# A change to a kernel

A Trainium2 kernel in raw Bass. Each change is traced through the code before it is run; then its result is given, and at the end why.

## The inputs

The reference program's inputs, by name, type and shape:

~~~text
x: float32 [16, 64, 256]
ctx_2048: float32 [16, 64, 256]
mask_BxSxS2_ff0: float32 [16, 64, 64]
g_xattn: float32 [2]
g_ffn: float32 [2]
L0_xattn_Wq: float32 [256, 256]
L0_xattn_bq: float32 [256]
L0_xattn_Wk: float32 [256, 256]
L0_xattn_bk: float32 [256]
L0_xattn_Wv: float32 [256, 256]
L0_xattn_bv: float32 [256]
L0_ffn_w_gate: float32 [1024, 256]
L0_ffn_w_up: float32 [1024, 256]
L0_ffn_w_down: float32 [256, 1024]
L0_ffn_ln_weight: float32 [1024]
L1_xattn_ln_w: float32 [256]
L1_xattn_ln_b: float32 [256]
L1_xattn_wq: float32 [2048, 256]
L1_xattn_wq_scale: float32 []
L1_xattn_q_in_scale: float32 [256]
L1_xattn_wqx: float32 [2048, 256]
L1_xattn_wqx_scale: float32 []
L1_xattn_qx_in_scale: float32 [256]
L1_xattn_wk: float32 [1024, 256]
L1_xattn_wk_scale: float32 []
L1_xattn_k_in_scale: float32 [256]
L1_xattn_wv: float32 [1024, 256]
L1_xattn_wv_scale: float32 []
L1_xattn_v_in_scale: float32 [256]
L1_xattn_w_kv_x: float32 [2048, 256]
L1_xattn_qln_w: float32 [128]
L1_xattn_qln_b: float32 [128]
L1_xattn_kln_w: float32 [128]
L1_xattn_kln_b: float32 [128]
L1_xattn_qxln_w: float32 [128]
L1_xattn_qxln_b: float32 [128]
L1_xattn_kxln_w: float32 [128]
L1_xattn_kxln_b: float32 [128]
L1_xattn_wproj: float32 [256, 4096]
L1_xattn_proj_w_scale: float32 []
L1_xattn_proj_in_scale: float32 []
L1_xattn_proj_smooth: float32 [4096]
L1_ffn_W1: float32 [7, 256, 256]
L1_ffn_Wg: float32 [7, 256, 256]
L1_ffn_W2: float32 [7, 256, 256]
L1_ffn_Ws1: float32 [256, 256]
L1_ffn_Wsg: float32 [256, 256]
L1_ffn_Ws2: float32 [256, 256]
L1_ffn_gate_w: float32 [256, 7]
L1_ffn_gate_b: float32 [7]
L1_ffn_biases: float32 [7]
~~~

## The kernel

This version passes the check below. Parts that the changes do not touch are left out, as marked.

~~~python
from contextlib import ExitStack, contextmanager
import concourse.bass as bass
from concourse import mybir
F32 = mybir.dt.float32
F32R = mybir.dt.float32r
BF16 = mybir.dt.bfloat16
U16 = mybir.dt.uint16
ALU = mybir.AluOpType
ACT = mybir.ActivationFunctionType
AX = mybir.AxisListType
P = 128
BATCH, SEQ, E = 16, 64, 256
TOK = BATCH * SEQ
TILES = TOK // P
KT = E // P
ST = 4
GROUPS = TILES // ST
INNER = 1024
HEADS, KV, D = 16, 8, 128
# ... lines 20 to 38 left out
def flamingo_program(nc, t):
    ctx = ExitStack()
    with ctx:
        def sb(name, shape, dt=F32):
            return ctx.enter_context(nc.sbuf_tensor(name, shape, dt))
        k = {
# ... lines 45 to 51 left out
            "inv": sb("inv", [P, 4 * KT]),
        }
        with ExitStack() as right, ExitStack() as left:
# ... lines 55 to 58 left out
            freed = (2, 3, 5, 6)
            ctx_out = OutputWeights(nc, "x", *([w[i][:].rearrange("p c (h f) -> p (c h) f", f=E) for i in freed] for w in (slots.hi, slots.lo)),
                                    [slots.lo_at[i] for i in freed], HEADS * D, range(4))
            k["kvx"] = nc.dram_tensor("kvx_rows", (TILES, P, 2 * KV * D), F32, kind="Internal").ap()
            k["wx"] = nc.dram_tensor("wx_parts", (3, 2, P, KT, Slots.CH), F32, kind="Internal").ap()
            k["xq"] = right.enter_context(nc.sbuf_tensor("xq_all", [P, 4, KT, TOK], BF16, side="right"))
            k["xq_at"] = nc.sbuf_top
            front(nc, t, k, own, slots)
            grouped_attention(nc, t, k, slots, own, ctx, own_out, ctx_out)
class Slots:
    CH = 512
    COUNT = 9
    def __init__(self, nc, c):
        def each(name, n, shape):
            tensors = [c.enter_context(nc.sbuf_tensor(f"{name}{i}", shape, F32R)) for i in range(n)]
            return tensors, [nc.sbuf_base - (n - i) * KT * self.CH * 4 for i in range(n)]
        self.hi, self.hi_at = each("w_hi", self.COUNT, [P, KT, self.CH])
        self.lo, self.lo_at = each("w_lo", self.COUNT, [P, KT, self.CH])
        self.p_hi, self.p_hi_at = each("p_hi", 4, [P, 4, E])
        self.p_lo, self.p_lo_at = each("p_lo", 4, [P, 4, E])
class PassWeights:
    CH = 512
    def __init__(self, nc, c, k, slots, kinds, places, cross):
        self.nc, self.k, self.cross, self.kinds = nc, k, cross, kinds
        L = self.L = "x" if cross else "c"
        def sb(name, shape, dt=F32):
            return c.enter_context(nc.sbuf_tensor(f"{L}_{name}", shape, dt))
# ... lines 86 to 91 left out
    def semaphores(self, take):
        L = self.L
# ... lines 94 to 112 left out
    def load(self, sp, t, n):
        kind, i = self.kinds[n]
        source = {"q": "L1_wqxT" if self.cross else "L1_wqT", "k": "L1_wkT", "v": "L1_wvT"}[kind]
        sp.dma_start(self.raw[n][:], t[source][:, i * self.CH:(i + 1) * self.CH].rearrange("(c p) f -> p c f", p=P)).then_inc(self.loaded[n], 16)
    def scale(self, dve):
        V = self.nc.vector
# ... lines 119 to 122 left out
        V.reciprocal(self.ismooth[:], self.smooth[:]).then_inc(self.scales, 1)
# ... lines 124 to 127 left out
    def mean(self, dve, n):
        V, s = self.nc.vector, self.sums[:, n, :]
        dve.wait_ge(self.loaded[n], 16)
        V.tensor_reduce(s, self.raw[n][:].rearrange("p c (h d) -> p (c h) d", d=D), AX.X, ALU.add).then_inc(self.sum_done, 1)
        dve.wait_ge(self.sum_done, self.centred_count(n))
        V.tensor_scalar(s, s, 1.0 / D, None, ALU.mult).then_inc(self.mean_done, 1)
    def centre(self, pool, n):
        pool.wait_ge(self.mean_done, self.centred_count(n))
        heads = self.raw[n][:].rearrange("p c (h d) -> p (c h) d", d=D)
        self.nc.gpsimd.tensor_tensor(heads, heads, bcast(self.sums[:, n, :], 2, D), ALU.subtract).then_inc(self.centred, 1)
    def high(self, act, n):
# ... lines 139 to 144 left out
        for c_ in range(KT):
            last = self.nc.scalar.activation(self.hi[n][:, c_, :], self.raw[n][:, c_, :], ACT.Copy, scale=self.sc[:, "qkv".index(kind), c_:c_ + 1])
        last.then_inc(self.hi_done, 1)
    def low(self, dve, n, earlier=False):
        if not earlier:
            dve.wait_ge(self.hi_done, n + 1)
        for c_ in range(KT):
            last = self.nc.vector.scalar_tensor_tensor(self.lo[n][:, c_, :], self.raw[n][:, c_, :], self.sc[:, "qkv".index(self.kinds[n][0]), c_:c_ + 1],
                                                       self.hi[n][:, c_, :].bitcast(F32), ALU.mult, ALU.subtract)
        last.then_inc(self.lo_done, 1)
class OutputWeights:
    CH = 512
# ... lines 157 to 162 left out
    def load(self, sp, t, i):
        at = self.first + i * self.CH
        sp.dma_start(self.raw[i][:], t["L1_wprojT"][at:at + self.CH, :].rearrange("(h d) f -> d h f", d=D)).then_inc(self.loaded[i], 16)
    def high(self, act, i):
        act.wait_ge(self.loaded[i], 16)
        self.nc.scalar.activation(self.hi[i], self.raw[i][:], ACT.Copy).then_inc(self.hi_done, 1)
    def low(self, pool, i):
        pool.wait_ge(self.hi_done, self.order.index(i) + 1)
        self.nc.gpsimd.tensor_tensor(self.lo[i], self.raw[i][:], self.hi[i].bitcast(F32), ALU.subtract).then_inc(self.lo_done, 1)
class Experts:
# ... lines 173 to 176 left out
    def __init__(self, nc, c, take, k, slots, qkT_at, banks, outputs):
        self.nc, self.k = nc, k
        def sb(name, shape, dt=F32):
            return c.enter_context(nc.sbuf_tensor("m_" + name, shape, dt))
# ... lines 181 to 190 left out
        self.xn, self.xnT = over("xn", [P, 2, E], xq_at + 8 * KB), over("xnT", [P, 2, KT, P], xq_at + 10 * KB)
# ... lines 192 to 232 left out
    def high(self, act, i):
        e, m = divmod(i, 3)
        act.wait_ge(self.raw_loaded[i % self.RING], 16 * (i // self.RING + 1))
        if e >= self.SETS:
            act.wait_ge(self.q["y_done"], 2 * (self.last_unit(e - self.SETS) + 1))
        self.nc.scalar.activation(self.w_hi[e % self.SETS][m][:], self.raw[i % self.RING][:], ACT.Copy).then_inc(self.q["w_hi_done"], 1)
    def low(self, pool, i):
        e, m = divmod(i, 3)
        pool.wait_ge(self.q["w_hi_done"], i + 1)
        self.nc.gpsimd.tensor_tensor(self.w_lo[e % self.SETS][m][:], self.raw[i % self.RING][:], self.w_hi[e % self.SETS][m][:].bitcast(F32),
                                     ALU.subtract).then_inc(self.q["w_lo_done"], 1)
    def moments(self, dve, j):
        V, q, u = self.nc.vector, self.q, j % 2
# ... lines 246 to 258 left out
    def normalise(self, dve, j):
        u = j % 2
        dve.wait_ge(self.q["rs_done"], j + 1)
        if j >= 2:
            dve.wait_ge(self.q["turned"], j - 1)
        self.nc.vector.tensor_scalar(self.xn[:, u, :], self.k["x"][:, j, :], self.mv[:, u, 0:1], self.rs[:, u:u + 1],
                                     ALU.subtract, ALU.mult).then_inc(self.q["normed"], 1)
    def turn(self, pe, j, bank):
        pe.wait_ge(self.q["normed"], j + 1)
        if j > 0:
            pe.wait_ge(self.q["lg_done"], j)
        for c_ in range(KT):
            last = self.nc.tensor.transpose(bank[:, c_ * P:(c_ + 1) * P], self.xn[:, j % 2, c_ * P:(c_ + 1) * P], self.k["ident"][:])
        last.then_inc(self.q["turned"], 1)
    def keep(self, act, j, bank):
        act.wait_ge(self.q["turned"], j + 1)
# ... lines 275 to 277 left out
        turned = bank[:, 0:E].rearrange("p (c n) -> p c n", c=KT)
        self.nc.scalar.activation(self.xnT[:, j % 2], turned, ACT.Copy).then_inc(self.q["xnT_done"], 1)
        self.nc.scalar.activation(self.xT_hi[:, :, j * P:(j + 1) * P], turned, ACT.Copy).then_inc(self.q["xhi_done"], 1)
    def rest(self, pool, j):
        pool.wait_ge(self.q["xhi_done"], j + 1)
        for c_ in range(KT):
# ... lines 284 to 290 left out
        for c_ in range(KT):
            last = self.nc.tensor.matmul(bank[:, E:E + self.X], self.xnT[:, j % 2, c_, :], self.gw[:, c_, :], start=c_ == 0, stop=c_ == KT - 1)
        last.then_inc(self.q["logits_done"], 1)
    def keep_logits(self, dve, j, bank):
# ... lines 295 to 298 left out
        self.nc.vector.tensor_tensor(self.lg[:, j, :], bank[:, E:E + self.X], self.gb[:], ALU.add).then_inc(self.q["lg_done"], 1)
    def less_max(self, dve, s):
        V, q, r = self.nc.vector, self.q, slice(s * ST, (s + 1) * ST)
        dve.wait_ge(q["lg_done"], (s + 1) * ST)
        V.tensor_reduce(self.mx[:, r], self.lg[:, r, :], AX.X, ALU.max).then_inc(q["mx_done"], 1)
        dve.wait_ge(q["mx_done"], s + 1)
        V.tensor_tensor(self.lg[:, r, :], self.lg[:, r, :], bcast(self.mx[:, r], 2, self.X), ALU.subtract).then_inc(q["sub_done"], 1)
    def exponent(self, act, s):
        r = slice(s * ST, (s + 1) * ST)
        act.wait_ge(self.q["sub_done"], s + 1)
        self.nc.scalar.activation(self.lg[:, r, :], self.lg[:, r, :], ACT.Exp).then_inc(self.q["exp_done"], 1)
    def route(self, dve, s):
        V, q, X, r = self.nc.vector, self.q, self.X, slice(s * ST, (s + 1) * ST)
# ... lines 312 to 315 left out
        V.reciprocal(sm, sm).then_inc(q["rec_done"], 1)
# ... lines 317 to 338 left out
        V.reciprocal(sm, sm).then_inc(q["wr_done"], 1)
# ... lines 340 to 360 left out
        for c_ in range(KT):
# ... lines 362 to 392 left out
    def hidden(self, dve, n, f):
        dve.wait_ge(self.q["silu_done"], n * KT + f + 1)
        dve.wait_ge(self.q["g_done"], n * KT + f + 1)
        if n > 0:
            dve.wait_ge(self.q["hlo_done"], (n - 1) * KT + f + 1)
        self.nc.vector.tensor_tensor(self.h[:, f, :], self.silu[:, f, :], self.first[f][1][:], ALU.mult).then_inc(self.q["h_done"], 1)
# ... lines 399 to 413 left out
class Norms:
    def __init__(self, nc, c, take, k):
        def sb(name, shape):
            return c.enter_context(nc.sbuf_tensor("ln_" + name, shape, F32))
# ... lines 418 to 423 left out
    def moments(self, dve, n, twice=False):
        V, u = self.nc.vector, n % 2
# ... lines 426 to 433 left out
    def apply(self, dve, n, out):
        dve.wait_ge(self.rstd_done, n + 1)
        for j in range(ST):
            self.nc.vector.tensor_scalar(out(j), self.tile(n, j), self.mv[:, n % 2, j, 0:1], self.rstd[:, n % 2, j:j + 1],
                                         ALU.subtract, ALU.mult).then_inc(self.normed, 1)
    def tile(self, n, j):
        return self.k["x"][:, (n % GROUPS) * ST + j, :]
    def on_pool(self, pool, n):
        pool.wait_ge(self.ve_done, n + 1)
        self.nc.gpsimd.tensor_tensor(self.rstd[:, n % 2, :], self.ve[:, n % 2, :], self.k["half"][:, 0:ST], ALU.pow).then_inc(self.rstd_done, 1)
class Ternary:
    def __init__(self, nc, c, take, k, values, raw, wsum):
        def sb(name, shape, dt=F32):
            return c.enter_context(nc.sbuf_tensor("tern_" + name, shape, dt))
        self.nc, self.k, self.values, self.raw, self.wsum = nc, k, values, raw, wsum
        self.colsum, self.mean, self.inverse = sb("colsum", [P, 3]), sb("mean", [P, 3]), sb("inverse", [P, 3])
# ... lines 450 to 457 left out
    def column_sum(self, act, n):
        act.wait_ge(self.loaded[n], 16)
        self.nc.scalar.activation(self.values[n][:], self.raw[n][:], ACT.Abs, accum_out=self.colsum[:, n:n + 1]).then_inc(self.colsum_done, 1)
# ... lines 461 to 463 left out
    def means(self, dve):
        dve.wait_ge(self.wsum_done, 1)
        self.nc.vector.tensor_scalar(self.mean[:], self.wsum[:, 0:3], 1.0 / (E * INNER), QUANT_EPS, ALU.mult, ALU.max).then_inc(self.mean_done, 1)
        dve.wait_ge(self.mean_done, 1)
        self.nc.vector.reciprocal(self.inverse[:], self.mean[:]).then_inc(self.inverse_done, 1)
    def scale(self, act, n):
        act.wait_ge(self.inverse_done, 1)
        self.nc.scalar.activation(self.raw[n][:], self.raw[n][:], ACT.Identity, scale=self.inverse[:, n:n + 1],
                                  bias=self.k["magic"][:, 0:1]).then_inc(self.scaled, 1)
    def clip(self, dve, n):
        V = self.nc.vector
        dve.wait_ge(self.scaled, n + 1)
        V.tensor_scalar(self.values[n][:], self.raw[n][:], MAGIC, 1.0, ALU.subtract, ALU.min).then_inc(self.clipped, 1)
        dve.wait_ge(self.clipped, n + 1)
        V.tensor_scalar(self.values[n][:], self.values[n][:], -1.0, None, ALU.max).then_inc(self.rounded, 1)
def front(nc, t, k, weights, slots):
    with phase_semaphores(nc) as take, ExitStack() as c:
        FC = INNER // P
        N = ST * P
        W = 4 * KT
        UNITS = GROUPS * W
        def sb(name, shape, dt=F32):
            return c.enter_context(nc.sbuf_tensor("f_" + name, shape, dt))
# ... lines 487 to 498 left out
        xn = sb("xn", [P, GROUPS, ST, E])
# ... lines 500 to 508 left out
        lw, lb, ins, inv = sb("lw", [P, KT]), sb("lb", [P, KT]), sb("ins", [P, W]), k["inv"]
# ... lines 510 to 518 left out
        CH, KC = 512, 2 * KV * D // 512
        ctxT = over("ctxT", [P, KT, TOK], slots.p_hi_at[0])
        kept = over("kept", [P, 4, CH], slots.p_hi_at[2])
        w_ctx = over("w_ctx", [P, KC, KT, CH], slots.p_lo_at[0])
        ctx_sums = sb("ctx_sums", [P, 2, 8])
        k["ctxT"], k["w_ctx"] = ctxT, w_ctx
        PRODUCTS = [(tile, chunk) for chunk in (2, 3, 0) for tile in range(TILES)]
        EARLY = 16
        RING = 8
        yb, kb = over("yb", [P, RING, N], at["h"], BF16), over("kb", [P, 2, N], at["h"] + 8 * KB, BF16)
        big = over("big", [P, 2, N], at["h"] + 10 * KB, BF16)
        k["late"] = over("lnT1", [P, KT, N], at["room"] + 832)
        lnT = [over("lnT0", [P, KT, N], at["xqT"]), k["late"]]
        qn = xn
        bank = [c.enter_context(nc.psum_tensor(f"f_bank{i}", [P, 512], F32)) for i in range(8)]
        tp, qk, vo, scores_at = bank[0:2], bank[2:4], bank[4:6], bank[6]
        gp, up, yp = bank[2:4], bank[4:6], bank[0:2]
        turned = bank[6:8]
        HALF = FC // 2
        tq = [bank[2:4], bank[2:4]]
        ln = Norms(nc, c, take, k)
        tern = Ternary(nc, c, take, k, values, raw, bank[7])
        wg, wu = (w[:].rearrange("p (c f) -> p c f", c=KT) for w in tern.values[:2])
        wd = tern.values[2][:].rearrange("p (c f) -> p c f", c=FC)
        names = ("consts_made", "x_loaded0", "x_loaded1", "qk_loaded", "v_loaded", "gate_loaded", "gate_made", "lnw_loaded", "ln_loaded",
                 "turned", "xnT_done", "qk_done", "qk_kept", "v_done", "v_kept", "sc_done", "masked", "max_done", "sub_done",
# ... lines 545 to 548 left out
                 "ins_done", "qturned", "lnT_done", "over_done", "clipped", "power_done", "lift_done", "big_done",
                 "ctx_loaded", "wctx_loaded0", "wctx_loaded1", "wctx_loaded2", "wctx_loaded3", "csum_done", "cmean_done", "ccentred",
                 "ctx_done", "ctx_kept", "stored0", "stored1", "stored2", "stored3")
# ... lines 552 to 557 left out
        weights.semaphores(take)
        block = c.enter_context(nc.Block())
        @block.sync
        def _(sp):
# ... lines 562 to 566 left out
            for dst, src in ((lw, 'L1_ln_w'), (lb, 'L1_ln_b')):
                sp.dma_start(dst[:], t[src]).then_inc(q['ln_loaded'], 16)
# ... lines 569 to 580 left out
            for n, src in enumerate(('L1_q_in_scale', 'L1_k_in_scale', 'L1_v_in_scale', 'L1_qx_in_scale')):
                sp.dma_start(ins[:, n * KT:(n + 1) * KT], t[src]).then_inc(q['ln_loaded'], 16)
            weights.load(sp, t, 3)
            sp.dma_start(w_ctx[:, 1], t['L1_wkvxT'][:, 1 * CH:2 * CH].rearrange('(c p) f -> p c f', p=P)).then_inc(q[f'wctx_loaded{1}'], 16)
            sp.dma_start(w_ctx[:, 2], t['L1_wkvxT'][:, 2 * CH:3 * CH].rearrange('(c p) f -> p c f', p=P)).then_inc(q[f'wctx_loaded{2}'], 16)
            sp.dma_start(w_ctx[:, 0], t['L1_wkvxT'][:, 0 * CH:1 * CH].rearrange('(c p) f -> p c f', p=P)).then_inc(q[f'wctx_loaded{0}'], 16)
            for n in range(4, len(weights.kinds)):
                weights.load(sp, t, n)
            sp.dma_start(ctxT[:], t['ctxT'].rearrange('(c p) n -> p c n', p=P)).then_inc(q['ctx_loaded'], 16)
            sp.dma_start(w_ctx[:, 3], t['L1_wkvxT'][:, 3 * CH:4 * CH].rearrange('(c p) f -> p c f', p=P)).then_inc(q[f'wctx_loaded{3}'], 16)
            sp.dma_start(lnw[:], t['L0_lnw'].rearrange('(o n) -> o n', o=1).broadcast_to([P, INNER])).then_inc(q['lnw_loaded'], 16)
            for e, (tile, chunk) in enumerate(PRODUCTS):
                sp.wait_ge(q['ctx_kept'], e + 1)
                sp.dma_start(k['kvx'][tile, :, chunk * CH:(chunk + 1) * CH], kept[:, e % 4, :]).then_inc(stored[e % 4], 16)
# ... lines 595 to 599 left out
        def _(pool):
            G = nc.gpsimd
            def weigh(s, j):
                pool.wait_ge(q["ssq_done"], s * ST + j + 1)
                G.tensor_tensor(h[:, s, j, :], h[:, s, j, :], lnw[:], ALU.mult).then_inc(q["hw_done"], 1)
            def centre_context(n):
                pool.wait_ge(q["cmean_done"], n + 1)
                heads = w_ctx[:, n].rearrange("p c (h d) -> p (c h) d", d=D)
                G.tensor_tensor(heads, heads, bcast(ctx_sums[:, n, :], 2, D), ALU.subtract).then_inc(q["ccentred"], 1)
            def rms(s):
                pool.wait_ge(q["ms_done"], s + 1)
                G.tensor_tensor(r[:, s, :], ms[:, s, :], k["half"][:, 0:ST], ALU.pow).then_inc(q["r_done"], 1)
            G.memset(k['half'][:], -0.5).then_inc(q['consts_made'], 1)
# ... lines 613 to 637 stand in the diff
            weigh(1, 1)
            weigh(1, 2)
            weigh(1, 3)
            rms(1)
            centre_context(1)
            ln.on_pool(pool, 4)
            ln.on_pool(pool, 5)
        @block.vector
        def _(dve):
# ... lines 647 to 652 left out
            def less_max(s):
# ... lines 654 to 663 left out
            def divide(s):
# ... lines 665 to 669 left out
                V.reciprocal(rc[:, s], sm[:, s]).then_inc(q["rec_done"], 1)
# ... lines 671 to 673 left out
            def add_attention(s):
# ... lines 675 to 681 left out
            def largest(s):
                dve.wait_ge(ln.normed, (GROUPS + s) * ST + ST)
                V.tensor_reduce(am[:, s], xn[:, s], AX.X, ALU.max, apply_absolute_value=True).then_inc(q["am_done"], 1)
            def token_scales(s):
# ... lines 686 to 688 left out
                V.reciprocal(sx[:, s], am[:, s]).then_inc(q["sx_done"], 1)
            def round_tokens(s):
                dve.wait_ge(q["sx_done"], s + 1)
                for j in range(ST):
                    V.tensor_scalar(xn[:, s, j, :], xn[:, s, j, :], sx[:, s, j:j + 1], MAGIC, ALU.mult, ALU.add).then_inc(q["rnd_done"], 1)
            def product_scales(s):
                dve.wait_ge(q["inv_done"], s + 1)
                dve.wait_ge(tern.mean_done, 1)
                V.tensor_scalar(dg[:, s], am[:, s], tern.mean[:, 0:1], None, ALU.mult).then_inc(q["d_done"], 1)
                V.tensor_scalar(du[:, s], am[:, s], tern.mean[:, 1:2], None, ALU.mult).then_inc(q["d_done"], 1)
            def hidden(s, n):
# ... lines 700 to 705 left out
            def hidden_largest(s, j):
                dve.wait_ge(q["hw_done"], s * ST + j + 1)
                V.tensor_reduce(ah[:, s, j:j + 1], h[:, s, j, :], AX.X, ALU.max, apply_absolute_value=True).then_inc(q["ah_done"], 1)
            def mean_square(s):
                dve.wait_ge(q["ssq_done"], s * ST + ST)
                V.tensor_scalar(ms[:, s], ssq[:, s], 1.0 / INNER, RMS_EPS, ALU.mult, ALU.add).then_inc(q["ms_done"], 1)
            def hidden_scales(s):
# ... lines 713 to 718 left out
                V.reciprocal(hinv[:, s], hm[:, s]).then_inc(q["hinv_done"], 1)
                V.tensor_scalar(od[:, s], hm[:, s], tern.mean[:, 2:3], k["gate"][:, 2:3], ALU.mult, ALU.mult).then_inc(q["hinv_done"], 1)
# ... lines 721 to 726 left out
            def add_ffn(s):
                for j in range(ST):
                    tile, i = k["x"][:, s * ST + j, :], s * ST + j
                    dve.wait_ge(q["y_done"], i + 1)
                    V.scalar_tensor_tensor(tile, yp[i % 2][:, 0:E], od[:, s, j:j + 1], tile, ALU.mult, ALU.add).then_inc(q["ffn_done"], 1)
                dve.wait_ge(q["ffn_done"], s * ST + ST)
            def context_mean(n):
                dve.wait_ge(q[f"wctx_loaded{n}"], 16)
                V.tensor_reduce(ctx_sums[:, n, :], w_ctx[:, n].rearrange("p c (h d) -> p (c h) d", d=D), AX.X, ALU.add).then_inc(q["csum_done"], 1)
                dve.wait_ge(q["csum_done"], n + 1)
                V.tensor_scalar(ctx_sums[:, n, :], ctx_sums[:, n, :], 1.0 / D, None, ALU.mult).then_inc(q["cmean_done"], 1)
            def round_two(u0):
# ... lines 739 to 751 left out
                for u in two:
                    s, w = u // W, u % W
                    dve.wait_ge(q["big_done"], u + 1)
# ... lines 755 to 846 stand in the diff
            round_two(2)
            ln.apply(dve, 5, lambda j: qn[:, 1, j, :])
            round_two(4)
        @block.scalar
        def _(act):
            A = nc.scalar
            def keep_tokens(s):
                act.wait_ge(q["turned"], s + 1)
                for c_ in range(KT):
                    A.activation(anT[:, s, c_, :], tp[c_][:], ACT.Copy).then_inc(q["xnT_done"], 1)
            def keep_qk(s, n):
                dst, bias = ((qT, bq), (kT, bk))[n]
                for f in range(KT):
                    act.wait_ge(q["qk_done"], s * 4 + n * 2 + f + 1)
                    A.activation(dst[:, s, f, :], qk[f][:], ACT.Identity, bias=bias[:, f:f + 1]).then_inc(q["qk_kept"], 1)
            def exponent(s):
                act.wait_ge(q["sub_done"], s + 1)
                for b in range(2):
                    rows = slice(b * SEQ, (b + 1) * SEQ)
                    A.activation(probs[rows, s, :, b * SEQ:(b + 1) * SEQ], s_[rows, s], ACT.Exp).then_inc(q["exp_done"], 1)
# ... lines 867 to 869 left out
            def keep_integers(s):
                for c_ in range(KT):
                    act.wait_ge(q["xturned"], s * KT + c_ + 1)
                    if s == 0 and c_ == 0:
                        act.wait_ge(q["o_done"], GROUPS * 2)
                    A.activation(xqT[:, s, c_, :], turned[c_][:], ACT.Identity, bias=k["unmagic"][:, 0:1]).then_inc(q["xqT_done"], 1)
            def gated(s, n):
# ... lines 877 to 882 left out
                A.activation(silu[:, i % 2, :], gp[i % 2][:], ACT.Silu, scale=dg[:, s, n // 2:n // 2 + 1]).then_inc(q["silu_done"], 1)
            def square(s, j):
                i = s * ST + j
                act.wait_ge(q["h_done"], 2 * i + 2)
                if i > 0:
                    act.wait_ge(q["ssq_done"], i)
                A.activation(junk[:], h[:, s, j, :], ACT.Square, accum_out=ssq[:, s, j:j + 1]).then_inc(q["ssq_done"], 1)
            def keep_hidden(s, j):
# ... lines 891 to 897 left out
            def keep_context(e):
                act.wait_ge(q["ctx_done"], e + 1)
                if e >= 4:
                    act.wait_ge(stored[e % 4], 16 * (e // 4))
                A.activation(kept[:, e % 4, :], context_bank(e)[:], ACT.Copy).then_inc(q["ctx_kept"], 1)
            def weigh_tokens(s):
                act.wait_ge(q["ln_loaded"], 96)
                act.wait_ge(q["qturned"], s + 1)
                for c_ in range(KT):
                    A.activation(lnT[s][:, c_, :], tq[s][c_][:], ACT.Identity, bias=lb[:, c_:c_ + 1],
                                 scale=lw[:, c_:c_ + 1]).then_inc(q["lnT_done"], 1)
            def over_scale(u):
                s, w = u // W, u % W
                act.wait_ge(q["ins_done"], 1)
# ... lines 912 to 915 left out
                A.activation(out, lnT[s][:, w % KT, :], ACT.Copy, scale=inv[:, w:w + 1]).then_inc(q["over_done"], 1)
            act.wait_ge(q['consts_made'], 7)
            keep_tokens(0)
# ... lines 919 to 1013 stand in the diff
        def _(pe):
            T = nc.tensor
            def turn(s):
                if s > 0:
                    pe.wait_ge(q["xnT_done"], s * KT)
                for j in range(ST):
                    pe.wait_ge(ln.normed, s * ST + j + 1)
                    for c_ in range(KT):
                        last = T.transpose(tp[c_][:, j * P:(j + 1) * P], an[:, s, j, c_ * P:(c_ + 1) * P], k["ident"][:])
                last.then_inc(q["turned"], 1)
# ... lines 1024 to 1066 left out
            def turn_integers(s):
                pe.wait_ge(q["rnd_done"], s * ST + ST)
                for c_ in range(KT):
# ... lines 1070 to 1073 left out
                    else:
                        pe.wait_ge(tern.mean_done, 1)
# ... lines 1076 to 1078 left out
            def gate_up(s, n):
# ... lines 1080 to 1082 left out
                if i == 0:
                    pe.wait_ge(tern.rounded, 2)
# ... lines 1085 to 1093 left out
            def turn_hidden(s, j):
# ... lines 1095 to 1105 left out
            def down(s, j):
                i = s * ST + j
                pe.wait_ge(q["hT_done"], 2 * i + 2)
                if i == 0:
                    pe.wait_ge(tern.rounded, 3)
# ... lines 1111 to 1116 left out
            def context(e):
# ... lines 1118 to 1121 left out
                if e % TILES == 0:
                    pe.wait_ge(q[f"wctx_loaded{chunk}"], 16)
                    if chunk < 2:
                        pe.wait_ge(q["ccentred"], chunk + 1)
                if e == EARLY:
                    pe.wait_ge(q["h_done"], GROUPS * 2 * ST)
                elif e >= 2:
                    pe.wait_ge(q["ctx_kept"], e - 1)
# ... lines 1130 to 1135 stand in the diff
                for j in range(ST):
                    pe.wait_ge(ln.normed, (2 * GROUPS + s) * ST + j + 1)
                    for c_ in range(KT):
                        last = T.transpose(tq[s][c_][:, j * P:(j + 1) * P], qn[:, s, j, c_ * P:(c_ + 1) * P], k["ident"][:])
                last.then_inc(q["qturned"], 1)
            pe.wait_ge(q['consts_made'], 7)
# ... lines 1142 to 1149 stand in the diff
            attend(0)
            project_qk(1)
            tern.total(pe)
            scores(1)
            project_v(1)
            turn_probs(1)
            turn_integers(0)
# ... lines 1157 to 1187 stand in the diff
            gate_up(1, 7)
# ... lines 1189 to 1199 stand in the diff
            down(0, 2)
            down(0, 3)
            context(19)
# ... lines 1203 to 1219 stand in the diff
            return c.enter_context(nc.sbuf_tensor(f"g_{name}", shape, dt))
        def ps(name):
            return c.enter_context(nc.psum_tensor(f"g_{name}", [P, 512], F32))
        CH = 512
        NN, NV, NP = 6, 2, 4
        NORMS = 4
# ... lines 1226 to 1232 left out
        kraw = [nc.alloc_sbuf_tensor_at(f"g_kraw{i}", [P, CH], F32, offset=xqc_at + (i * 3 + 1) * KT * P * 4) for i in range(2)]
        stats, eps = sb("stats", [P, NORMS, 2, 6]), sb("eps", [P, 1])
        sb("unused", [P, 983])
        ve, rs, qn = sb("ve", [P, NORMS, 4]), sb("rs", [P, NORMS, 4]), sb("qn", [P, 2, CH])
        ex = sb("ex", [P, 2, CH])
        mx, sm, rc = sb("mx", [P, 2, 8]), sb("sm", [P, 2, 8]), sb("rc", [P, 2, 8])
        pT = sb("pT", [P, 2, GH, P])
        yb, kb = (sb(name, [P, 2, 2 * CH], BF16) for name in ("yb", "kb"))
        ksq, kve, krs = sb("ksq", [P, KV, D + 1]), sb("kve", [P, TILES * KV]), sb("krs", [P, TILES * KV])
        cat = sb("cat", [P, 2, 2 * GH, P], F32R)
        late_kept = [pT[:, i].rearrange("p g m -> p (g m)") for i in range(2)]
        late_kept += [nc.alloc_sbuf_tensor_at(f"g_late_kept{i}", [P, CH], F32, offset=nc.sbuf_base - (2 - i) * CH * 4)[:] for i in range(2)]
        proj = [ps("proj0"), ps("proj1"), ps("proj2")]
        turns = [ps("turn0"), ps("turn1")]
        sp_ = ps("scores")
        op = c.enter_context(nc.psum_tensor("g_op", [P, 2, CH], F32))
        moe = Experts(nc, c, take, k, slots, qkT_at, [[proj[0], proj[1]], [sp_, turns[1]]], [op[:, 0], op[:, 1]])
        MATRIX = {TILES + 1 + i: i for i in range(6)}
        TOKENS = {TILES + 2 + j: j for j in range(5)}
        UNITS = len(moe.UNITS)
        CHUNKS = (("k", 0), ("q", 0), ("q", 1), ("k", 1), ("q", 2), ("q", 3), ("v", 0), ("v", 1))
        OWN_PLACE = {("q", 0): 0, ("q", 1): 1, ("q", 2): 2, ("q", 3): 3, ("k", 0): 4, ("k", 1): 5, ("v", 0): 6, ("v", 1): 7}
# ... lines 1255 to 1259 left out
        names = ("eps_made", "xqc_done", "qkv_done", "turned", "sc_done", "pt_done", "pv_done", "yh_done", "sq_done", "stats_done", "var_done", "tev_done",
                 "vev_done", "exp_done", "ptev_done", "qn_done", "kn_done", "max_done", "sub_done", "sum_done", "rec_done",
                 "pn_done", "q1_done", "clipped", "abs_done", "k_done", "big_done", "cat_done", "x_done", "ve_done", "rs_done",
                 "ctx_done", "ctx_kept", "stored0", "stored1", "stored2", "stored3", "over_done", "early_clipped", "early_abs", "early_power", "early_big", "early_done", "late_clipped", "late_abs", "late_power", "late_big", "late_done", "k_loaded0", "k_loaded1", "kn_loaded", "ksq_done", "kve_done", "krs_done", "v_loaded0", "v_loaded1", "hi_stored", "lo_stored", "back1", "back2", "back3")
# ... lines 1264 to 1272 left out
        def weights(n):
# ... lines 1274 to 1278 left out
        def bank(n, i):
# ... lines 1280 to 1308 left out
        with nc.Block() as block:
            @block.sync
            def _(sp):
                def norm_keys(n):
                    if n > 0:
                        sp.wait_ge(q["kve_done"], n)
                    sp.dma_start(ksq[:, :, 0:D], k["kvx"][n, :, 0:2 * CH].rearrange("p (h d) -> p h d", d=D)).then_inc(q["kn_loaded"], 16)
# ... lines 1316 to 1320 left out
                for e in range(TILES):
                    sp.wait_ge(q["ctx_kept"], e + 1)
                    sp.dma_start(k["kvx"][e, :, CH:2 * CH], late_kept[e % 4]).then_inc(stored[e % 4], 16)
# ... lines 1324 to 1338 left out
                def values(n):
                    sp.dma_start(v[:, n % 2, :], k["kvx"][n - TILES, :, 2 * CH:4 * CH]).then_inc(v_loaded[n % 2], 16)
                def keys(n, i):
                    sp.dma_start(kraw[i][:], k["kvx"][n - TILES, :, i * CH:(i + 1) * CH]).then_inc(k_loaded[i], 16)
# ... lines 1343 to 1509 left out
            def _(dve):
# ... lines 1511 to 1525 left out
                def scale(n, i):
                    at = measured(n, i)
                    dve.wait_ge(q["rs_done"], at + 1)
                    if n > 0 or i >= 2:
                        dve.wait_ge(q["turned"], n * NN + i - 1)
                    V.tensor_tensor(qn[:, i % 2, :].rearrange("p (h d) -> p h d", d=D), bank(n, i)[:].rearrange("p (h d) -> p h d", d=D),
                                    bcast(rs[:, at % NORMS, :], 2, D), ALU.mult).then_inc(q["qn_done"], 1)
                def less_max(n, h):
# ... lines 1534 to 1541 left out
                def total(n, h):
# ... lines 1543 to 1548 left out
                    V.reciprocal(rc[:, h, :], sm[:, h, :]).then_inc(q["rec_done"], 1)
                def unload(n, h):
# ... lines 1551 to 1553 left out
                    V.tensor_tensor(yb[:, h, :].rearrange("p (b h s) -> p b h s", b=2, s=SEQ),
                                    op[:].rearrange("p b (h s) -> p b h s", s=SEQ),
                                    bcast(bcast(weights(n).ismooth[:, 2 * GH * h:2 * GH * (h + 1)], 1, 2), 3, SEQ), ALU.mult).then_inc(q["q1_done"], 1)
                def clip(n, h):
                    dve.wait_ge(q["q1_done"], n * 2 + h + 1)
                    V.tensor_scalar(yb[:, h, :], yb[:, h, :], FP8_MAX, -FP8_MAX, ALU.min, ALU.max).then_inc(q["clipped"], 1)
# ... lines 1560 to 1590 left out
                def add_x(n):
# ... lines 1592 to 1595 left out
                    V.scalar_tensor_tensor(tile, proj[OUT_BANK][:, 0:E], weights(n).coef[:, 1:2], tile, ALU.mult, ALU.add).then_inc(q["x_done"], 1)
# ... lines 1597 to 1729 left out
                moe.hidden(dve, 4, 0)
                moe.hidden(dve, 4, 1)
                moe.add(dve, 3)
                for n in range(5, UNITS):
                    moe.hidden(dve, n, 0)
                    moe.hidden(dve, n, 1)
# ... lines 1736 to 1738 left out
            def _(act):
                A = nc.scalar
                def add_eps(n, i):
                    at = measured(n, i)
                    act.wait_ge(q["stats_done"], stats_to(n, i))
# ... lines 1744 to 1750 stand in the diff
                def key_squares(n):
                    act.wait_ge(q["kn_loaded"], 16 * (n + 1))
                    A.activation(ksq[:, :, 0:D], ksq[:, :, 0:D], ACT.Square, scale=D ** -0.5).then_inc(q["ksq_done"], 1)
                def scale(n, i):
# ... lines 1755 to 1760 left out
                    else:
                        act.wait_ge(q["rs_done"], measured(n, i) + 1)
                        source, by = bank(n, i), rs[:, measured(n, i) % NORMS, :]
                    if n > 0 or i >= 2:
                        act.wait_ge(q["turned"], n * NN + i - 1)
# ... lines 1766 to 1768 left out
                def keep_qk(n, i):
                    act.wait_ge(q["turned"], n * NN + i + 1)
# ... lines 1771 to 1773 left out
                    A.activation(qkT[:, n % 2, at:at + 4, :], turns[TURN_BANK[i]][:].rearrange("p (h m) -> p h m", h=4), ACT.Identity,
                                 bias=lnp[:, w + 1:w + 2], scale=lnp[:, w:w + 1]).then_inc(q["tev_done"], 1)
                def keep_v(n, i):
                    if not cross(n):
                        act.wait_ge(q["qkv_done"], projected(n, NN + i))
                        A.activation(v[:, n % 2, i * CH:(i + 1) * CH], bank(n, NN + i)[:], ACT.Copy).then_inc(q["vev_done"], 1)
                def exponent(n, h):
                    act.wait_ge(q["sub_done"], n * 2 + h + 1)
                    A.activation(ex[:, h, :], ex[:, h, :], ACT.Exp, scale=D ** -0.5).then_inc(q["exp_done"], 1)
# ... lines 1783 to 1789 left out
                def over_scale(u):
                    view = u // KT
                    A.activation(k["xq"][:, view, u % KT, ST * P:TOK], k["late"][:, u % KT, :], ACT.Copy, scale=k["inv"][:, u:u + 1]).then_inc(q["over_done"], 1)
# ... lines 1793 to 1941 left out
            def _(pe):
                T = nc.tensor
# ... lines 1944 to 1978 left out
                def context(e):
                    if e >= 2:
                        pe.wait_ge(q["ctx_kept"], e - 1)
                    for c_ in range(KT):
                        last = T.matmul(op[:, e % 2], k["ctxT"][:, c_, e * P:(e + 1) * P], k["w_ctx"][:, 1, c_, :], start=c_ == 0, stop=c_ == KT - 1)
                    last.then_inc(q["ctx_done"], 1)
                def turn(n, i):
# ... lines 1986 to 2004 left out
                    last.then_inc(q["turned"], 1)
# ... lines 2006 to 2042 left out
                def output_half(n, h):
# ... lines 2044 to 2055 left out
                    for hd in range(2 * GH * h, 2 * GH * (h + 1)):
                        for part, w in enumerate((out.hi, out.lo)):
                            last = T.matmul(proj[OUT_BANK][:, 0:E], cat[:, h, hd % (2 * GH), :], w[hd // 4][:, hd % 4, :],
                                            start=hd == 0 and part == 0, stop=hd == HEADS - 1 and part == 1)
                    last.then_inc(q["yh_done"], 1)
                def output(n):
# ... lines 2062 to 2071 stand in the diff
                    context(3)
                    project(n, 3)
                    context(4)
                    project(n, 4)
                    turn(n, 1)
                    context(5)
                    turn(n, 2)
                    context(6)
                    context(7)
                    project(n, 5)
                    turn(n, 3)
                    project(n, 6)
                    turn(n, 4)
# ... lines 2085 to 2181 left out
def kernel(**a):
# ... lines 2183 to 2189 left out
    def turned(name):
        return np.ascontiguousarray(np.asarray(a[name]).T)
    ins = {
# ... lines 2193 to 2221 left out
~~~

## The check

Each version is built for the chip and then run in the instruction-level simulator with its race detector on. The run must end, and the outputs must be finite and agree with the reference within bounds. A version can fail by a data race, a semaphore race, a deadlock, NaN or inf, wrong values, a read of memory that it has not written, or a refusal by the build. The simulator fills memory that was never written with NaN and refuses most reads of bytes that still belong to an earlier tile.

## Change 1, to the kernel above

~~~diff
--- before.py
+++ after.py
@@ -613,25 +613,25 @@
             G.memset(k['ident'][:], 0.0).then_inc(q['consts_made'], 1)
             pool.wait_ge(q['consts_made'], 2)
             G.affine_select(out=k['ident'][:], in_=k['ident'][:], compare_op=ALU.not_equal, fill=1.0, base=0, pattern=[[-1, P]], channel_multiplier=1).then_inc(q['consts_made'], 1)
+            ln.on_pool(pool, 0)
             G.memset(k['ones'][:], 1.0).then_inc(q['consts_made'], 1)
             G.memset(k['magic'][:], MAGIC).then_inc(q['consts_made'], 1)
             G.memset(probs[:], 0.0).then_inc(q['consts_made'], 1)
             G.memset(k['unmagic'][:], -MAGIC).then_inc(q['consts_made'], 1)
-            ln.on_pool(pool, 0)
             weights.centre(pool, 0)
             weights.centre(pool, 1)
+            ln.on_pool(pool, 1)
             weights.centre(pool, 2)
-            ln.on_pool(pool, 1)
             ln.on_pool(pool, 2)
+            weights.centre(pool, 3)
+            centre_context(0)
             ln.on_pool(pool, 3)
-            weights.centre(pool, 3)
             pool.wait_ge(q['lnw_loaded'], 16)
             weigh(0, 0)
             weigh(0, 1)
-            centre_context(0)
             weigh(0, 2)
+            weigh(0, 3)
             weights.centre(pool, 4)
-            weigh(0, 3)
             weigh(1, 0)
             weights.centre(pool, 5)
             rms(0)
@@ -755,92 +755,92 @@
                     V.tensor_tensor(k["xq"][:, w // KT, w % KT, s * N:(s + 1) * N], big[:, u % 2, :], kb[:, u % 2, :], ALU.subtract)
             dve.wait_ge(x_loaded[0], 16)
             ln.moments(dve, 0)
+            weights.mean(dve, 0)
             ln.apply(dve, 0, lambda j: an[:, 0, j, :])
-            weights.mean(dve, 0)
             weights.mean(dve, 1)
-            weights.mean(dve, 2)
             dve.wait_ge(x_loaded[1], 16)
             ln.moments(dve, 1)
             ln.apply(dve, 1, lambda j: an[:, 1, j, :])
             dve.wait_ge(q['v_loaded'], 48)
             less_max(0)
+            weights.mean(dve, 2)
             keep_values(0)
             divide(0)
+            add_attention(0)
+            ln.moments(dve, 2)
             dve.wait_ge(q['gate_made'], 1)
             weights.scale(dve)
-            add_attention(0)
-            ln.moments(dve, 2)
+            ln.apply(dve, 2, lambda j: xn[:, 0, j, :])
             weights.mean(dve, 3)
-            ln.apply(dve, 2, lambda j: xn[:, 0, j, :])
             largest(0)
+            tern.means(dve)
             context_mean(0)
             token_scales(0)
-            tern.means(dve)
+            less_max(1)
+            tern.clip(dve, 0)
             round_tokens(0)
-            less_max(1)
             keep_values(1)
             divide(1)
+            add_attention(1)
+            tern.clip(dve, 1)
+            product_scales(0)
+            ln.moments(dve, 3)
             weights.low(dve, 0)
-            add_attention(1)
-            product_scales(0)
-            tern.clip(dve, 0)
-            tern.clip(dve, 1)
-            ln.moments(dve, 3)
+            ln.apply(dve, 3, lambda j: xn[:, 1, j, :])
             hidden(0, 0)
-            ln.apply(dve, 3, lambda j: xn[:, 1, j, :])
+            largest(1)
             hidden(0, 1)
-            largest(1)
-            weights.mean(dve, 4)
-            hidden(0, 2)
-            hidden(0, 3)
             token_scales(1)
             round_tokens(1)
+            hidden(0, 2)
+            product_scales(1)
+            hidden(0, 3)
+            weights.mean(dve, 4)
             hidden(0, 4)
-            product_scales(1)
+            weights.low(dve, 1)
             hidden(0, 5)
-            weights.mean(dve, 5)
+            context_mean(1)
             hidden(0, 6)
             hidden_largest(0, 0)
+            hidden(0, 7)
             tern.clip(dve, 2)
-            hidden(0, 7)
             hidden(1, 0)
-            weights.low(dve, 1)
-            context_mean(1)
+            hidden_largest(0, 1)
             hidden(1, 1)
             mean_square(0)
-            hidden_largest(0, 1)
             hidden(1, 2)
+            weights.mean(dve, 5)
+            hidden(1, 3)
             hidden_largest(0, 2)
-            hidden(1, 3)
-            weights.low(dve, 2)
             hidden(1, 4)
             hidden_largest(0, 3)
+            weights.low(dve, 2)
+            hidden(1, 5)
+            hidden(1, 6)
+            hidden_scales(0)
             weights.low(dve, 3)
-            hidden_scales(0)
-            hidden(1, 5)
             round_hidden(0, 0)
-            hidden(1, 6)
+            weights.low(dve, 4)
             round_hidden(0, 1)
-            weights.low(dve, 4)
             hidden(1, 7)
+            dve.wait_ge(q['ln_loaded'], 96)
+            V.reciprocal(inv[:], ins[:]).then_inc(q['ins_done'], 1)
             hidden_largest(1, 0)
+            mean_square(1)
+            hidden_largest(1, 1)
+            hidden_largest(1, 2)
             round_hidden(0, 2)
-            hidden_largest(1, 1)
-            mean_square(1)
-            hidden_largest(1, 2)
             round_hidden(0, 3)
             hidden_largest(1, 3)
             hidden_scales(1)
+            add_ffn(0)
             round_hidden(1, 0)
-            add_ffn(0)
             ln.moments(dve, 4, twice=True)
             round_hidden(1, 1)
+            ln.apply(dve, 4, lambda j: qn[:, 0, j, :])
             round_hidden(1, 2)
-            ln.apply(dve, 4, lambda j: qn[:, 0, j, :])
             round_hidden(1, 3)
             weights.low(dve, 5)
-            dve.wait_ge(q['ln_loaded'], 96)
-            V.reciprocal(inv[:], ins[:]).then_inc(q['ins_done'], 1)
             round_two(0)
             add_ffn(1)
             ln.moments(dve, 5, twice=True)
@@ -919,95 +919,95 @@
             act.wait_ge(q['qk_loaded'], 64)
             keep_qk(0, 0)
             keep_qk(0, 1)
+            keep_tokens(1)
             tern.column_sum(act, 0)
-            keep_tokens(1)
             exponent(0)
             keep_probs(0)
             act.wait_ge(q['gate_loaded'], 32)
             A.activation(k['gate'][:], gate_raw[:], ACT.Tanh).then_inc(q['gate_made'], 1)
             tern.column_sum(act, 1)
+            tern.column_sum(act, 2)
+            keep_qk(1, 0)
+            keep_qk(1, 1)
+            tern.scale(act, 0)
+            exponent(1)
             weights.high(act, 0)
-            keep_qk(1, 0)
-            tern.column_sum(act, 2)
-            keep_qk(1, 1)
-            exponent(1)
+            weights.high(act, 1)
             keep_probs(1)
-            tern.scale(act, 0)
-            weights.high(act, 1)
+            tern.scale(act, 1)
+            keep_integers(0)
+            tern.scale(act, 2)
             keep_context(0)
-            tern.scale(act, 1)
             keep_context(1)
-            keep_integers(0)
+            gated(0, 0)
             keep_context(2)
+            gated(0, 1)
             keep_context(3)
-            weights.high(act, 2)
-            gated(0, 0)
-            tern.scale(act, 2)
-            gated(0, 1)
-            keep_context(4)
             gated(0, 2)
             square(0, 0)
-            keep_context(5)
             gated(0, 3)
-            square(0, 1)
+            weights.high(act, 2)
+            keep_context(4)
             gated(0, 4)
             gated(0, 5)
+            keep_context(5)
+            square(0, 1)
             gated(0, 6)
             keep_context(6)
+            square(0, 2)
             keep_integers(1)
             gated(0, 7)
             keep_context(7)
             gated(1, 0)
-            weights.high(act, 3)
-            square(0, 2)
-            gated(1, 1)
             square(0, 3)
             keep_context(8)
+            keep_context(9)
+            gated(1, 1)
             gated(1, 2)
             square(1, 0)
-            keep_context(9)
             gated(1, 3)
+            keep_context(10)
             gated(1, 4)
-            keep_context(10)
             square(1, 1)
+            keep_context(11)
             gated(1, 5)
-            keep_context(11)
             keep_context(12)
             gated(1, 6)
+            weights.high(act, 3)
+            gated(1, 7)
+            keep_context(13)
             weights.high(act, 4)
             weights.high(act, 5)
-            keep_context(13)
-            gated(1, 7)
             square(1, 2)
+            keep_hidden(0, 0)
             keep_context(14)
             square(1, 3)
             keep_context(15)
+            keep_hidden(0, 1)
             keep_context(EARLY)
-            keep_hidden(0, 0)
             keep_context(17)
-            keep_hidden(0, 1)
+            weights.high(act, 6)
+            keep_context(18)
             keep_hidden(0, 2)
-            keep_context(18)
             keep_hidden(0, 3)
-            weights.high(act, 6)
             weights.high(act, 7)
+            keep_hidden(1, 0)
             keep_context(19)
-            keep_hidden(1, 0)
+            keep_context(20)
             keep_hidden(1, 1)
             weigh_tokens(0)
             over_scale(0)
             over_scale(1)
-            keep_context(20)
+            over_scale(2)
             keep_hidden(1, 2)
             keep_hidden(1, 3)
             keep_context(21)
-            over_scale(2)
             over_scale(3)
             over_scale(4)
             over_scale(5)
             keep_context(22)
+            over_scale(6)
             keep_context(23)
-            over_scale(6)
             over_scale(7)
             weigh_tokens(1)
         @block.tensor
@@ -1130,6 +1130,10 @@
                 for c_ in range(KT):
                     last = T.matmul(context_bank(e)[:], ctxT[:, c_, tile * P:(tile + 1) * P], w_ctx[:, chunk, c_, :], start=c_ == 0, stop=c_ == KT - 1)
                 last.then_inc(q["ctx_done"], 1)
+            def context_left(e):
+                pe.wait_ge(q["ccentred"], 2)
+                for c_ in range(KT):
+                    T.matmul(turned[e][:], ctxT[:, c_, e * P:(e + 1) * P], w_ctx[:, 1, c_, :], start=c_ == 0, stop=c_ == KT - 1)
             def turn_normed(s):
                 if s > 0:
                     pe.wait_ge(q["lnT_done"], s * KT)
@@ -1142,8 +1146,8 @@
             turn(0)
             pe.wait_ge(q['qk_loaded'], 64)
             project_qk(0)
+            turn(1)
             scores(0)
-            turn(1)
             pe.wait_ge(q['v_loaded'], 48)
             project_v(0)
             turn_probs(0)
@@ -1157,31 +1161,31 @@
             attend(1)
             context(0)
             context(1)
+            gate_up(0, 0)
             context(2)
             context(3)
-            gate_up(0, 0)
             gate_up(0, 1)
             context(4)
+            gate_up(0, 2)
+            gate_up(0, 3)
             context(5)
-            gate_up(0, 2)
+            gate_up(0, 4)
+            turn_integers(1)
+            gate_up(0, 5)
             context(6)
-            gate_up(0, 3)
-            gate_up(0, 4)
-            gate_up(0, 5)
-            turn_integers(1)
             gate_up(0, 6)
             context(7)
             gate_up(0, 7)
+            context(8)
             gate_up(1, 0)
-            context(8)
+            context(9)
             gate_up(1, 1)
-            context(9)
             gate_up(1, 2)
+            context(10)
             gate_up(1, 3)
-            context(10)
+            context(11)
             gate_up(1, 4)
             gate_up(1, 5)
-            context(11)
             context(12)
             gate_up(1, 6)
             context(13)
@@ -1189,11 +1193,11 @@
             context(14)
             context(15)
             turn_hidden(0, 0)
+            turn_hidden(0, 1)
             context(EARLY)
             context(17)
-            turn_hidden(0, 1)
+            context(18)
             down(0, 0)
-            context(18)
             turn_hidden(0, 2)
             down(0, 1)
             turn_hidden(0, 3)
@@ -1203,17 +1207,19 @@
             turn_hidden(1, 0)
             context(20)
             turn_hidden(1, 1)
+            turn_normed(0)
             down(1, 0)
-            turn_normed(0)
             turn_hidden(1, 2)
+            context(21)
             down(1, 1)
-            context(21)
-            context(22)
             turn_hidden(1, 3)
             down(1, 2)
             down(1, 3)
+            context(22)
             context(23)
+            context_left(0)
             turn_normed(1)
+            context_left(1)
 def grouped_attention(nc, t, k, slots, own, ctx, own_out, ctx_out):
     with phase_semaphores(nc) as take, ExitStack() as c:
         def sb(name, shape, dt=F32):
@@ -1744,7 +1750,8 @@
                     A.activation(ve[:, at % NORMS, :].rearrange("p (a b) -> p a b", b=2), stats[:, at % NORMS, :, 2::3], ACT.Identity,
                                  bias=eps[:], scale=1.0 / D).then_inc(q["var_done"], 1)
                 def keep_context(e):
-                    act.wait_ge(q["ctx_done"], e + 1)
+                    if e >= 2:
+                        act.wait_ge(q["ctx_done"], e - 1)
                     if e >= 4:
                         act.wait_ge(stored[e % 4], 16)
                     A.activation(late_kept[e % 4], op[:, e % 2], ACT.Copy).then_inc(q["ctx_kept"], 1)
@@ -2062,10 +2069,8 @@
                     output_half(n, 0)
                     output_half(n, 1)
                 def ahead(n):
-                    context(0)
                     project(n, 0)
                     project(n, 1)
-                    context(1)
                     context(2)
                     project(n, 2)
                     turn(n, 0)
~~~

### Trace

1. Hunks in order.
 - Pool: `ln.on_pool(pool, 0)` moves ahead of four memsets; centres, `centre_context(0)` and `weigh` are permuted.
 - Vector: means, clips, lows, `hidden_largest` and `add_attention` are permuted. `add_attention(0)` now precedes the `gate_made` wait, and the `inv` reciprocal comes earlier.
 - Scalar: `high`, `keep_context`, `square`, `keep_hidden` and `over_scale` are permuted.
 - PE: new `context_left(e)` writes `turned[e]` (banks 6, 7); its permuted list ends with `context_left(0)`, `turn_normed(1)`, `context_left(1)`.
 - Second phase: `keep_context` waits `ctx_done >= e - 1`, only for `e >= 2`; `ahead` loses `context(0)` and `context(1)`.

2. Do the left-over products reach their reader? Front has eight one-bank tensors, so `turned` is banks 6 and 7. The second phase allocates proj0-2 (0-2), turn0-1 (3-4), scores (5), then `g_op` of two banks: 6 and 7. `op[:, e % 2]` for e = 0, 1 is therefore the bank of `turned[e]`. Both products use `ctxT` tile e and `w_ctx[:, 1]`, stored to columns `CH:2*CH`. Name and shape differ, bytes agree.

3. Are banks 6, 7 free when `context_left` writes? Their last reader is `keep_hidden(1,3)`. `down(1,3)` has i = 7 and waits `hT_done >= 16`; it stands earlier on PE. The code of `keep_hidden` is left out, but 16 is two increments for each of eight tiles. `wsum` in bank 7 was read before `mean_done`. `w_ctx[:, 1]` is centred at `ccentred` 2, and that wait is printed. Each group is closed: c_ = 0 starts, c_ = 1 stops, one bank each.

4. `context_left` has no increment. Is the phase-two read ordered? The front `nc.Block()` closes before the next phase opens; phase two likewise reads `xq`, whose final subtraction in `round_two` carries no increment. The order rests on the block end, whose code is unseen. PE writes PSUM in issue order, by the Trainium skill's PSUM page, and a drain is a completion signal there.

5. Phase-two counts: `context(2)` waits `ctx_kept >= 1`, from `keep_context(0)`, now free to run. It makes `ctx_done` 1; `keep_context(2)` asks 1. `keep_context(4)` asks 3, given by contexts 2, 3, 4. `keep_context(7)` asks 6, given by 2 to 7. Stores still see eight `ctx_kept`. Consistent.

6. Pool start: `on_pool(0)` reads `half`; the earlier `consts_made >= 2` wait needs both memsets, so `half` has landed. Seven constants still get made. Vector `apply(1)` needs `on_pool(1)`, behind centres 0 and 1; means 0 and 1 precede it. `apply(3)` needs `on_pool(3)`, behind centre 3 and `centre_context(0)`; `mean(3)` and `context_mean(0)` precede. No cycle.

7. Middle. PE `turn(1)` before `scores(0)` needs `apply(1)`, ahead of `less_max(0)`. `tern.clip(0)` needs `tern.scale(0)`, now before `exponent(1)`; `tern.means` needs column sum 2, before `keep_qk(1,0)`. `context(6)` asks `ctx_kept` 5, after `keep_context(4)`, issued before `gated(0,4)`. `low(3)` waits `high(3)`, which follows `gated(1,6)`; that needs no later hidden. `low(4)` waits `high(4)` after `gated(1,7)`; `gate_up(1,7)` needs only older hiddens. `square(1,3)` needs `hidden(1,7)`, after `round_hidden(0,1)`. All advance.

8. Tail. `turn_hidden(0,0)` and `(0,1)` follow each other; the keep of the first comes before `keep_context(14)`. `context(18)` asks 17, from `keep_context(16)`. `add_ffn(0)` now precedes `round_hidden(1,0)`; of the rounded hiddens, its four downs need only those of group 0. `turn_normed(0)` needs `apply(4)`, before `round_hidden(1,2)`. `context(22)` asks 21, from `keep_context(20)`; `context(23)` asks 22, from `keep_context(21)`, after `keep_hidden(1,3)`. `over_scale(2)` writes `yb` over group 0 of `h`, consumed by then. No cycle.

9. Does `add_attention(0)` read `gate` before `gate_made`? Its body is left out. Tanh follows `keep_probs(0)` on Scalar, so `o_done` would not order it. The printed use of `gate` is `hidden_scales`, much later; the wait stays directly before `weights.scale`. This cannot be decided from the printed lines.

10. Forecast: no printed line fails. The riskiest new access is the read of `op` across the phases; equal banks, `hT_done` 16 and the block end close it. The hidden body in step 9 keeps a race possible. A pass is expected.

Verdict before the run: it passes the check (chance of passing: 75 in 100).

### Result

The version read memory that it had not written, or went out of bounds.

~~~text
RuntimeError: Attempt to read data for psum tensor g_op (id: 15) accessed memory that's potentially conflicting with
  - f_bank6 (line 533, 
~~~

## Trying a fix

The message says that a read through g_op (id 15) meets bytes held by f_bank6; the text is cut after "line 533". The change lets keep_context(0) of the second phase read op[:, 0] with no context(0) before it. The last writer is context_left(0), through turned[0], which is f_bank6. Eight front banks make turned banks 6 and 7; six single-bank tensors before g_op put its halves there too. Equal addresses do not transfer ownership. The removed context(0) was the write that made the bytes g_op's. keep_context(1) has the same slip with f_bank7. The repair must read both products through the tensors that wrote them, while e = 2 to 7 stays on op. Carrying turned in k does so and keeps the early products; restoring contexts 0 and 1 would undo the change.

~~~diff
--- before.py
+++ after.py
@@ -535,4 +535,5 @@
         gp, up, yp = bank[2:4], bank[4:6], bank[0:2]
         turned = bank[6:8]
+        k["context_left"] = turned
         HALF = FC // 2
         tq = [bank[2:4], bank[2:4]]
@@ -1755,5 +1756,6 @@
                     if e >= 4:
                         act.wait_ge(stored[e % 4], 16)
-                    A.activation(late_kept[e % 4], op[:, e % 2], ACT.Copy).then_inc(q["ctx_kept"], 1)
+                    product = k["context_left"][e][:] if e < 2 else op[:, e % 2]
+                    A.activation(late_kept[e % 4], product, ACT.Copy).then_inc(q["ctx_kept"], 1)
                 def key_squares(n):
                     act.wait_ge(q["kn_loaded"], 16 * (n + 1))
~~~

Writer and reader now name f_bank6 and f_bank7, and no count or allocation changes. Context(2) and context(3) still wait for the keeps before writing banks 6 and 7 through op. The new risk is using a PSUM handle after its stack has closed; k["late"] crosses phases similarly, but was placed by offset. A race across the block end may also have been hidden. A pass is likelier than not. Chance of passing: 77 in 100.

The patched version passed the check.

The run confirms that the last writer's handle may read both leftovers after its stack has closed; it was not made on a chip. Engines, addresses, counts and order stay the same, so the patch corrects ownership in the simulator rather than the data on the banks: the program does the same, and only the check is quiet. That the products land before the keeps read them still rests on the end of the front block, whose code is not printed. It gives up nothing. "Restoring contexts 0 and 1 would undo the change" is too wide: the reordering would stay. No run tested e = 1 alone.

## Why change 1 failed

The rule is the check's own: most reads of bytes that still belong to an earlier tile are refused, and equal addresses do not pass ownership on. Before the change, `context(0)` and `context(1)` wrote each half of `op`, and the wait for `e + 1` put those writes ahead of the keeps.

On a chip both names stand for the same physical PSUM bytes; the Trainium skill's PSUM page says that tensors aliasing a bank share even its written-bits. The same address would hold the products; the naming objection is the checker's. Neither version was run on a chip.

The trace in hindsight. Step 2 went wrong: "Name and shape differ, bytes agree." It found the exact aliasing and dismissed it, although the check states that the simulator "refuses most reads of bytes that still belong to an earlier tile". Step 10 repeated the error by closing the access with "equal banks".

Step 4's example of `xq` supports the order that it argues, but says nothing of ownership: `xq_all` is one tensor allocated outside both phases, so its writer and reader share it.

Step 3's arithmetic for 16 holds. The possible race in step 9 is not what the message reports; the patched version leaves that order alone and passed, so the simulator found none there.

To carry over. When a change leaves data in PSUM for a later phase, check that the reader uses the same tensor allocation as the writer, not merely the same banks, because this simulator tracks ownership by tensor.
